# A change to a kernel

A Trainium2 kernel in raw Bass. Each change is traced through the code before it is run; then its result is given, and at the end why.

## The inputs

The reference program's inputs, by name, type and shape:

~~~text
L0_attn_a_x: float32 [4, 1024, 128]
L0_attn_a_w_wave: float32 [128, 24]
L0_attn_a_b_wave: float32 [24]
L0_attn_a_w_query: float32 [128, 128]
L0_attn_a_b_query: float32 [128]
L0_attn_a_key_weight: float32 [16]
L0_attn_a_w_se1: float32 [128, 32]
L0_attn_a_b_se1: float32 [32]
L0_attn_a_w_se2: float32 [32, 128]
L0_attn_a_b_se2: float32 [128]
L0_attn_a_w_out: float32 [128, 128]
L0_attn_b_W_in: float32 [128, 512]
L0_attn_b_W_A: float32 [256, 16]
L0_attn_b_W_B: float32 [256, 16]
L0_attn_b_W_C: float32 [256, 16]
L0_attn_b_W_out: float32 [256, 128]
L0_attn_b_norm_w: float32 [256]
L0_ffn_ln1_g: float32 [128]
L0_ffn_ln1_b: float32 [128]
L0_ffn_w_qkv: float32 [128, 384]
L0_ffn_b_qkv: float32 [384]
L0_ffn_w_o: float32 [128, 128]
L0_ffn_b_o: float32 [128]
L0_ffn_ln2_g: float32 [128]
L0_ffn_ln2_b: float32 [128]
L0_ffn_gate_w: float32 [128, 8]
L0_ffn_gate_b: float32 [8]
L0_ffn_W1: float32 [8, 128, 512]
L0_ffn_b1: float32 [8, 512]
L0_ffn_W2: float32 [8, 512, 128]
L0_ffn_b2: float32 [8, 128]
L1_attn_a_norm_w: float32 [128]
L1_attn_a_skip_w: float32 [256, 128]
L1_attn_a_in_w: float32 [256, 128]
L1_attn_a_conv_w: float32 [256, 4]
L1_attn_a_conv_b: float32 [256]
L1_attn_a_wd1: float32 [64, 256]
L1_attn_a_wd2: float32 [256, 64]
L1_attn_a_wd2_b: float32 [256]
L1_attn_a_wb: float32 [16, 256]
L1_attn_a_wc: float32 [16, 256]
L1_attn_a_A_log: float32 [256, 16]
L1_attn_a_W_D: float32 [256]
L1_attn_a_out_w: float32 [128, 256]
L1_attn_b_norm_w: float32 [128]
L1_attn_b_norm_b: float32 [128]
L1_attn_b_in_w: float32 [512, 128]
L1_attn_b_in_b: float32 [512]
L1_attn_b_conv_w: float32 [256, 1, 4]
L1_attn_b_conv_b: float32 [256]
L1_attn_b_xproj_w: float32 [33, 256]
L1_attn_b_A_log: float32 [16]
L1_attn_b_D: float32 [256]
L1_attn_b_out_w: float32 [128, 256]
L1_attn_b_out_b: float32 [128]
L1_ffn_gate_w: float32 [128, 8]
L1_ffn_gate_b: float32 [8]
L1_ffn_sw1: float32 [1, 128, 256]
L1_ffn_sb1: float32 [1, 256]
L1_ffn_sw2: float32 [1, 128, 128]
L1_ffn_sb2: float32 [1, 128]
L1_ffn_rw1: float32 [8, 128, 256]
L1_ffn_rb1: float32 [8, 256]
L1_ffn_rw2: float32 [8, 128, 128]
L1_ffn_rb2: float32 [8, 128]
L2_attn_a_attention_mask: int32 [4, 256]
L2_attn_a_ln_attn_g: float32 [128]
L2_attn_a_ln_attn_b: float32 [128]
L2_attn_a_Wq: float32 [128, 128]
L2_attn_a_bq: float32 [128]
L2_attn_a_Wk: float32 [128, 128]
L2_attn_a_bk: float32 [128]
L2_attn_a_Wv: float32 [128, 128]
L2_attn_a_bv: float32 [128]
L2_attn_a_ln_conv_g: float32 [128]
L2_attn_a_ln_conv_b: float32 [128]
L2_attn_a_conv_w: float32 [128, 32, 4]
L2_attn_a_conv_b: float32 [128]
L2_attn_a_ln_boom_g: float32 [128]
L2_attn_a_ln_boom_b: float32 [128]
L2_attn_a_Wb: float32 [512, 128]
L2_attn_a_bb: float32 [512]
L2_attn_a_Wu: float32 [128, 512]
L2_attn_a_bu: float32 [128]
L2_attn_b_W_qkv: float32 [384, 128]
L2_attn_b_b_qkv: float32 [384]
L2_attn_b_W_out: float32 [128, 128]
L2_attn_b_b_out: float32 [128]
L2_ffn_router_weight: float32 [16, 128]
L2_ffn_e_bias: float32 [16]
L2_ffn_gate_w: float32 [16, 64, 128]
L2_ffn_up_w: float32 [16, 64, 128]
L2_ffn_down_w: float32 [16, 128, 64]
L2_ffn_sh_gate_w: float32 [128, 128]
L2_ffn_sh_up_w: float32 [128, 128]
L2_ffn_sh_down_w: float32 [128, 128]
L3_attn_a_g_ln: float32 [128]
L3_attn_a_Wq: float32 [128, 128]
L3_attn_a_Wkv: float32 [128, 256]
L3_attn_a_Wo: float32 [128, 128]
L3_attn_b_Wq: float32 [128, 128]
L3_attn_b_Wk: float32 [128, 128]
L3_attn_b_Wv: float32 [128, 128]
L3_attn_b_Wo: float32 [128, 128]
L3_attn_b_Wg: float32 [16, 128]
L3_attn_b_bg: float32 [16]
L3_ffn_Wr: float32 [128, 32]
L3_ffn_br: float32 [32]
L3_ffn_Wg_s: float32 [128, 64]
L3_ffn_bg_s: float32 [64]
L3_ffn_Wu_s: float32 [128, 64]
L3_ffn_bu_s: float32 [64]
L3_ffn_Wd_s: float32 [64, 128]
L3_ffn_bd_s: float32 [128]
L3_ffn_Wg: float32 [32, 128, 64]
L3_ffn_bg: float32 [32, 64]
L3_ffn_Wu: float32 [32, 128, 64]
L3_ffn_bu: float32 [32, 64]
L3_ffn_Wd: float32 [32, 64, 128]
L3_ffn_bd: float32 [32, 128]
~~~

## The kernel

This version passes the check below. Parts that the changes do not touch are left out, as marked.

~~~python
from collections import namedtuple
from contextlib import ExitStack
import concourse.bass as bass
from concourse import mybir
F32 = mybir.dt.float32
BF16 = mybir.dt.bfloat16
I32 = mybir.dt.int32
U32 = mybir.dt.uint32
ALU = mybir.AluOpType
ACT = mybir.ActivationFunctionType
AX = mybir.AxisListType
BATCH, SEQ, C = 4, 1024, 128
TOKENS = BATCH * SEQ
TB = 512
NTB = TOKENS // TB
def semaphores(nc, stage, names):
    return namedtuple("Semaphores", names)(*(nc.alloc_semaphore(f"{stage}_{n}") for n in names.split()))
# ... lines 18 to 22 left out
def norm(nc, name, src, dst, eps, center=True, gain=None, shift=None):
    nt = len(src)
    with ExitStack() as ctx:
        def sb(n, shape):
            return ctx.enter_context(nc.sbuf_tensor(f"{name}_{n}", shape, F32))
# ... lines 28 to 122 left out
def moe(nc, name, kind, h, x, w):
# ... lines 124 to 127 left out
    NT = len(tiles)
    SUB = TB // 128
    has_bias = w.get("bias_a") is not None
    has_down_bias = w.get("down_bias") is not None
    with ExitStack() as ctx:
        def sb(n, shape, dt=F32):
            return ctx.enter_context(nc.sbuf_tensor(f"{name}_{n}", shape, dt))
# ... lines 135 to 161 left out
        rest = sb("rest", [128, SUB, E])
# ... lines 163 to 176 left out
        loads = []
# ... lines 178 to 202 left out
        def _(pool):
# ... lines 204 to 213 left out
            pool.affine_select(out=ident_bf[:], in_=ident_bf[:], compare_op=ALU.not_equal, fill=1.0, base=0,
                               pattern=[[-1, 128]], channel_multiplier=1).then_inc(s.consts, 1)
            for part in range(3):
                rows = sel[32 * part:32 * part + 32]
                pool.affine_select(out=rows, in_=rows, compare_op=ALU.is_ge, fill=0.0, base=0,
                                   pattern=[[128, n_routed], [1, 128]], channel_multiplier=-F).then_inc(s.consts, 1)
                pool.wait_ge(s.consts, n + 2 + 2 * part)
                pool.affine_select(out=rows, in_=rows, compare_op=ALU.is_ge, fill=0.0, base=F - 1,
                                   pattern=[[-128, n_routed], [-1, 128]], channel_multiplier=F).then_inc(s.consts, 1)
                pool.wait_ge(s.consts, n + 3 + 2 * part)
            if kind != "L3":
                pool.affine_select(out=later[:], in_=later[:], compare_op=ALU.is_gt, fill=0.0, base=0,
                                   pattern=[[1, E], [-1, E]], channel_multiplier=0).then_inc(s.consts, 1)
        CONSTS = 10 if kind == "L3" else 12
        @block.tensor
        def _(pe):
            pe.wait_ge(s.consts, CONSTS)
            pe.wait_ge(s.loads, 16 * len(loads))
            with pe.Fori(0, NTB) as b:
# ... lines 233 to 238 left out
                def project(n):
                    t = tiles[n]
                    rows = shared if t < 0 else 128
                    pe.wait_ge(s.gated_ready, b * NT + n + 1)
                    nc.tensor.matmul(gate_ps[0:rows, n % 2, :], sa[:] if t < 0 else wa[:, t, :], hb[:],
                                     start=True, stop=True).then_inc(s.gate, 1)
                    if glu:
                        pe.wait_ge(s.hid1_ready, b * NT + n + 1)
                        nc.tensor.matmul(up_ps[0:rows, n % 2, :], sbb[:] if t < 0 else wb[:, t, :], hb[:],
                                         start=True, stop=True).then_inc(s.up, 1)
# ... lines 249 to 254 left out
                def down(n):
# ... lines 256 to 258 left out
                    last = n == NT - 1
# ... lines 260 to 318 left out
        def _(dve):
# ... lines 320 to 324 left out
            with dve.Fori(0, NTB) as b:
# ... lines 326 to 369 left out
                elif kind == "L3":
# ... lines 371 to 373 left out
                    for q in range(SUB):
                        last = V.max(top8[:, q, :], rt[:, q, :])
                    link(last)
                    dve.nop(nofuse=True)
                    for q in range(SUB):
                        last = V.match_replace(rw[:, q, :], top8[:, q, :], rt[:, q, :], -1.0)
# ... lines 380 to 460 left out
def attention_inputs(nc, name, h, scratch, v_all, w):
    inter, bias = w["interleaved"], w.get("bq") is not None
    with ExitStack() as ctx:
        def sb(n, shape, dt=F32):
            return ctx.enter_context(nc.sbuf_tensor(f"{name}_{n}", shape, dt))
# ... lines 466 to 473 left out
        rest = sb("rest", [128, 2, TB])
# ... lines 475 to 478 left out
        loads = [(wqk[:, 0, :], w["wq"]), (wqk[:, 1, :], w["wk"]), (wv[:], w["wv"])]
# ... lines 480 to 597 left out
def attention(nc, name, scratch, v_all, target, w):
# ... lines 599 to 601 left out
    with ExitStack() as ctx:
        def sb(n, shape, dt=F32):
            return ctx.enter_context(nc.sbuf_tensor(f"{name}_{n}", shape, dt))
# ... lines 605 to 622 left out
        ident = sb("ident", [128, 128])
# ... lines 624 to 628 left out
        on = sb("on", [128, TB])
# ... lines 630 to 633 left out
        stacks = (s.stacks0, s.stacks1)
# ... lines 635 to 646 left out
        NU = len(units(0)) + len(units(1))
# ... lines 648 to 674 left out
        def _(pool):
# ... lines 676 to 688 left out
            pool.affine_select(out=total[:], in_=total[:], compare_op=ALU.not_equal, fill=1.0, base=-DH,
                               pattern=[[-32, 4]], channel_multiplier=1).then_inc(s.consts, 1)
            pool.affine_select(out=ident[:], in_=ident[:], compare_op=ALU.not_equal, fill=1.0, base=0,
                               pattern=[[-1, 128]], channel_multiplier=1).then_inc(s.consts, 1)
            pool.affine_select(out=ident_bf[:], in_=ident_bf[:], compare_op=ALU.not_equal, fill=1.0, base=0,
                               pattern=[[-1, 128]], channel_multiplier=1).then_inc(s.consts, 1)
            if causal:
                pool.affine_select(out=mask_k[:], in_=mask_k[:], compare_op=ALU.is_ge, fill=NEG, base=-384,
                                   pattern=[[1, 896]], channel_multiplier=-1).then_inc(s.consts, 1)
                pool.affine_select(out=mask_q[:], in_=mask_q[:], compare_op=ALU.is_ge, fill=NEG, base=384,
                                   pattern=[[-1, 896]], channel_multiplier=1).then_inc(s.consts, 1)
# ... lines 700 to 722 left out
        def _(pe):
# ... lines 724 to 792 left out
            def project(it, g):
                pe.wait_ge(s.on_ready, it + 2)
                nc.tensor.matmul(y_ps[:], wo[:, g, :], on[:], start=True, stop=True).then_inc(s.y, 1)
# ... lines 796 to 852 left out
        def _(act):
# ... lines 854 to 861 left out
            def half_step(G, z, half, last):
                nu = len(units(half))
                base = G * NU + (len(units(0)) if half else 0)
# ... lines 865 to 886 left out
        def _(dve):
# ... lines 888 to 934 left out
            def half_step(b, g, half, first, last):
                G = b * 4 + g
# ... lines 937 to 972 left out
def project(nc, name, src, outs):
# ... lines 974 to 976 left out
    with ExitStack() as ctx:
        def sb(n, shape):
            return ctx.enter_context(nc.sbuf_tensor(f"{name}_{n}", shape, F32))
# ... lines 980 to 983 left out
        loads = []
# ... lines 985 to 1009 left out
                            mm = nc.tensor.matmul(out_ps[0:o["rows"], m % slots, :],
                                                  weights[0:kr, n, k, 0:o["rows"]], src[k][0:kr, tok],
                                                  start=(k == 0), stop=(k == nk - 1))
                        mm.then_inc(s.product, 1)
        def take(engine, compute):
            engine.sem_inc(s.taken, slots)
            engine.wait_ge(s.loads, 16 * len(loads))
            with engine.Fori(0, BATCH) as b:
                for j in range(2):
                    tok = bass.ds(b * SEQ + j * TB, TB)
                    for n, o in enumerate(outs):
# ... lines 1021 to 1023 left out
                        compute(n, o, o["dst"][0:o["rows"], tok], out_ps[0:o["rows"], m % slots, :]).then_inc(
# ... lines 1025 to 1031 left out
                    return nc.vector.scalar_tensor_tensor(out=dst, in0=ps, scalar=bias[0:o["rows"], n:n + 1],
                                                          in1=dst, op0=ALU.add, op1=ALU.add)
# ... lines 1034 to 1043 left out
def causal_conv(nc, name, tiles, weight, shift):
    nt, taps = len(tiles), 4
    with ExitStack() as ctx:
        def sb(n, shape):
            return ctx.enter_context(nc.sbuf_tensor(f"{name}_{n}", shape, F32))
# ... lines 1049 to 1051 left out
        s = semaphores(nc, name, "loads first chain summed done")
# ... lines 1053 to 1059 left out
        def _(act):
            act.wait_ge(s.loads, 32)
            with act.Fori(0, BATCH) as b:
                tok = bass.ds(b * SEQ, SEQ)
                for t in range(nt):
                    nc.scalar.activation(acc[:, t % 2], tiles[t][:, tok], ACT.Identity, bias=bt[:, t:t + 1],
                                         scale=wt[:, t, taps - 1:taps]).then_inc(s.first, 1)
                for t in range(nt):
                    act.wait_ge(s.summed, b * nt + t + 1)
# ... lines 1069 to 1072 left out
        def _(dve):
            dve.wait_ge(s.loads, 32)
            with dve.Fori(0, BATCH) as b:
                for t in range(nt):
                    dve.wait_ge(s.first, b * nt + t + 1)
# ... lines 1078 to 1085 left out
                    v.then_inc(s.summed, 1)
    release(nc, s)
def pointwise(nc, name, steps):
    s = semaphores(nc, name, "loads step")
    with ExitStack() as ctx:
        scalars, loads = {}, []
# ... lines 1092 to 1117 left out
def grouped_conv(nc, name, h, target, weight, shift):
    with ExitStack() as ctx:
        def sb(n, shape):
            return ctx.enter_context(nc.sbuf_tensor(f"{name}_{n}", shape, F32))
# ... lines 1122 to 1124 left out
        s = semaphores(nc, name, "zeroed loads product taken")
# ... lines 1126 to 1160 left out
def pooled_mix(nc, name, q, k, v, target):
    with ExitStack() as ctx:
        def sb(n, shape, dt=F32):
            return ctx.enter_context(nc.sbuf_tensor(f"{name}_{n}", shape, dt))
        count = sb("count", [128, SEQ], I32)
        inv = sb("inv", [128, SEQ])
        one = sb("one", [128, SEQ])
        t1, t2 = sb("t1", [128, SEQ]), sb("t2", [128, SEQ])
        s = semaphores(nc, name, "consts setup step")
        block = ctx.enter_context(nc.Block())
        @block.gpsimd
        def _(pool):
            pool.iota(count[:], pattern=[[1, SEQ]], base=1, channel_multiplier=0).then_inc(s.consts, 1)
# ... lines 1174 to 1197 left out
def mean_gate(nc, name, xc, gate, w_c):
    with ExitStack() as ctx:
        def sb(n, shape):
            return ctx.enter_context(nc.sbuf_tensor(f"{name}_{n}", shape, F32))
# ... lines 1202 to 1206 left out
        s = semaphores(nc, name, "loads consts c_product c_ready g_product g_ready")
# ... lines 1208 to 1213 left out
            pool.memset(mean[:], 1.0 / 16).then_inc(s.consts, 1)
        @block.tensor
        def _(pe):
            pe.wait_ge(s.loads, 16)
            pe.wait_ge(s.consts, 1)
            with pe.Fori(0, BATCH) as b:
                for j in range(2):
                    tok = bass.ds(b * SEQ + j * TB, TB)
                    pe.wait_ge(s.c_ready, b * 2 + j + 1)
                    pe.nop(nofuse=True)
                    for t in range(2):
                        mm = nc.tensor.matmul(c_ps[:, j, :], wc[:, t, :], xc[t][:, tok], start=(t == 0), stop=(t == 1))
                    mm.then_inc(s.c_product, 1)
                    pe.wait_ge(s.c_ready, b * 2 + j + 3)
                    pe.wait_ge(s.g_ready, b * 2 + j + 1)
                    nc.tensor.matmul(g_ps[:, j, :], mean[:], c[:, j, :], start=True, stop=True).then_inc(s.g_product, 1)
        @block.scalar
        def _(act):
            act.sem_inc(s.c_ready, 2)
            act.sem_inc(s.g_ready, 2)
            with act.Fori(0, BATCH) as b:
                for j in range(2):
                    act.wait_ge(s.c_product, b * 2 + j + 1)
                    nc.scalar.activation(c[:, j, :], c_ps[:, j, :], ACT.Copy).then_inc(s.c_ready, 1)
                    act.wait_ge(s.g_product, b * 2 + j + 1)
                    act.nop(nofuse=True)
                    nc.scalar.activation(gate[:, bass.ds(b * SEQ + j * TB, TB)], g_ps[:, j, :],
                                         ACT.Sigmoid).then_inc(s.g_ready, 1)
    release(nc, s)
# ... lines 1243 to 1254 stand in the diff
        decay = sb("decay", [128, 2, SEQ])
# ... lines 1256 to 1277 stand in the diff
                            pool.wait_ge(s.rows_read, b * (N * R) + n * R + 3)
                        pool.wait_ge(s.state, b * K + k + 1)
# ... lines 1280 to 1300 stand in the diff
                        repeat(b, n + 1)
                    for t in range(NT):
                        k = n * NT + t
                        pe.wait_ge(s.hc_ready, b * K + k + 3)
                        if n == 0:
                            pe.wait_ge(s.y_read, b * NT + t + 1)
                        for j in range(2):
                            mm = nc.tensor.matmul(y_ps[:, t, j, :], ident[:], hc[:, k % 2, j * TB:(j + 1) * TB],
                                                  start=(n == 0), stop=(n == N - 1))
                        mm.then_inc(s.summed, 1)
        @block.scalar
        def _(act):
            act.sem_inc(s.rows_read, 2)
            act.sem_inc(s.y_read, NT)
            if a_log is not None:
                act.wait_ge(s.loads, 16)
                nc.scalar.activation(a_col[:], a_col[:], ACT.Exp).then_inc(s.a_step, 1)
# ... lines 1318 to 1325 stand in the diff
                        act.wait_ge(s.rows, b * (N * R) + m + 1)
                        if r == 0:
                            act.wait_ge(s.hc_ready, b * K + max(n * NT, 1))
                        nc.scalar.activation(to[:, n % 2], row_ps[:, m % 2].rearrange("p j t -> p (j t)"),
                                                 ACT.Copy).then_inc(s.rows_read, 1)
                    if not shared_decay:
                        for t in range(NT):
                            k = n * NT + t
                            act.wait_ge(s.state, b * K + k + 1)
                            act.nop(nofuse=True)
                            nc.scalar.activation(decay[:, k % 2], delta[t][:, bass.ds(b * SEQ, SEQ)], ACT.Exp,
                                                 scale=a_col[:, t, n:n + 1]).then_inc(s.decay_ready, 1)
                for t in range(NT):
                    act.wait_ge(s.summed, b * K + K - NT + t + 3)
# ... lines 1340 to 1345 stand in the diff
            dve.sem_inc(s.hc_ready, 2)
            dve.sem_inc(s.summed, 2)
            with dve.Fori(0, BATCH) as b:
                for n in range(N):
                    for t in range(NT):
                        k = n * NT + t
                        dve.wait_ge(s.bu_ready, b * K + k + 1)
                        if shared_decay:
                            dve.wait_ge(s.rows_read, b * (N * R) + n * R + 5)
                        else:
                            dve.wait_ge(s.rows_read, b * (N * R) + n * R + 4)
                            dve.wait_ge(s.decay_ready, b * K + k + 1)
                        dve.wait_ge(s.hc_ready, b * K + k + 2)
                        nc.vector.tensor_tensor_scan(hs[:], decay[:, n % 2 if shared_decay else k % 2], bu[:, k % 2],
                                                     0.0, ALU.mult, ALU.add).then_inc(s.state, 1)
                        dve.wait_ge(s.state, b * K + k + 3)
                        dve.wait_ge(s.summed, b * K + k + 1)
                        nc.vector.tensor_tensor(hc[:, k % 2], hs[:], cn[:, n % 2], ALU.mult).then_inc(s.hc_ready, 1)
    release(nc, s)
def softplus(nc, name, tiles):
    nt = len(tiles)
    with ExitStack() as ctx:
        a = ctx.enter_context(nc.sbuf_tensor(f"{name}_a", [128, 2, SEQ], F32))
        s = semaphores(nc, name, "a_step done")
        block = ctx.enter_context(nc.Block())
        @block.scalar
        def _(act):
            act.sem_inc(s.done, 2)
            with act.Fori(0, BATCH) as b:
                for t in range(nt):
# ... lines 1376 to 1382 left out
                    for n, step in enumerate(steps):
                        step().then_inc(s.a_step, 1)
                        act.wait_ge(s.a_step, b * (3 * nt) + 3 * t + n + 1)
        @block.vector
        def _(dve):
            with dve.Fori(0, BATCH) as b:
                for t in range(nt):
                    tok = bass.ds(b * SEQ, SEQ)
                    dve.wait_ge(s.a_step, b * (3 * nt) + 3 * t + 3)
# ... lines 1392 to 1394 left out
def clipped_decay(nc, name, rows):
    s = semaphores(nc, name, "clipped step")
    with nc.Block() as block:
        @block.vector
        def _(dve):
            with dve.Fori(0, BATCH) as b:
                r = rows[:, bass.ds(b * SEQ, SEQ)]
                nc.vector.tensor_scalar(r, r, -5.0, 0.0, ALU.max, ALU.min).then_inc(s.clipped, 1)
        @block.scalar
        def _(act):
            with act.Fori(0, BATCH) as b:
                r = rows[:, bass.ds(b * SEQ, SEQ)]
                act.wait_ge(s.clipped, b + 1)
                act.nop(nofuse=True)
                nc.scalar.activation(r, r, ACT.Exp).then_inc(s.step, 1)
                act.wait_ge(s.step, b * 2 + 1)
                act.nop(nofuse=True)
                nc.scalar.activation(r, r, ACT.Exp, scale=-1.0).then_inc(s.step, 1)
    release(nc, s)
def feature_map(nc, name, q, k, scale):
    with ExitStack() as ctx:
        low = ctx.enter_context(nc.sbuf_tensor(f"{name}_low", [128, 2, SEQ], F32))
        s = semaphores(nc, name, "low_ready expd done")
# ... lines 1418 to 1440 left out
def gated_linear_attention(nc, name, q, k, v, gate, y):
    NT = 8
    with ExitStack() as ctx:
        def sb(n, shape):
            return ctx.enter_context(nc.sbuf_tensor(f"{name}_{n}", shape, F32))
# ... lines 1446 to 1456 left out
        s = semaphores(nc, name, "consts rep ks_ready gs_ready kv_ready state qs_ready summed y_read")
        K = NT
        block = ctx.enter_context(nc.Block())
        @block.gpsimd
        def _(pool):
# ... lines 1462 to 1468 left out
            pool.affine_select(out=sel_i[:], in_=sel_i[:], compare_op=ALU.is_ge, fill=0.0, base=0,
                               pattern=[[128, NT], [1, 128]], channel_multiplier=-8).then_inc(s.consts, 1)
            pool.wait_ge(s.consts, 5)
            pool.affine_select(out=sel_i[:], in_=sel_i[:], compare_op=ALU.is_ge, fill=0.0, base=7,
                               pattern=[[-128, NT], [-1, 128]], channel_multiplier=8).then_inc(s.consts, 1)
            pool.affine_select(out=sel_g[:], in_=sel_g[:], compare_op=ALU.is_ge, fill=0.0, base=0,
                               pattern=[[128, NT], [1, 128]], channel_multiplier=-64).then_inc(s.consts, 1)
            pool.wait_ge(s.consts, 7)
            pool.affine_select(out=sel_g[:], in_=sel_g[:], compare_op=ALU.is_ge, fill=0.0, base=63,
                               pattern=[[-128, NT], [-1, 128]], channel_multiplier=64).then_inc(s.consts, 1)
            n = 8
            for h in range(2):
                part = sel_j[:, :, 64 * h:64 * h + 64].rearrange("p t (i j) -> p t i j", i=8)
                pool.affine_select(out=part, in_=part, compare_op=ALU.not_equal, fill=1.0, base=-8 * h,
                                   pattern=[[-16, NT], [0, 8], [-1, 8]], channel_multiplier=1).then_inc(s.consts, 1)
                n += 1
                pool.wait_ge(s.consts, n)
            for i in range(8):
                for t in range(NT):
                    part = sum_j[:, t, 16 * t:16 * t + 16].rearrange("p (h j) -> p h j", h=2)
                    pool.affine_select(out=part, in_=part, compare_op=ALU.not_equal, fill=1.0, base=-8 * i,
                                       pattern=[[-64, 2], [-1, 8]], channel_multiplier=1).then_inc(s.consts, 1)
# ... lines 1491 to 1494 left out
        def _(pe):
            pe.wait_ge(s.consts, CONSTS)
            with pe.Fori(0, BATCH) as b:
                for t in range(NT):
# ... lines 1499 to 1514 left out
                    if t == 0:
                        pe.wait_ge(s.y_read, b + 1)
# ... lines 1517 to 1519 left out
                    mm.then_inc(s.summed, 1)
        @block.scalar
        def _(act):
            act.sem_inc(s.ks_ready, 1)
            act.sem_inc(s.gs_ready, 1)
            act.sem_inc(s.y_read, 1)
            with act.Fori(0, BATCH) as b:
                for t in range(NT):
# ... lines 1528 to 1530 left out
                    nc.scalar.activation(ks[:], rep_ps[:, 0].rearrange("p j t -> p (j t)"), ACT.Copy).then_inc(
                        s.ks_ready, 1)
                    act.wait_ge(s.rep, g * 4 + 3)
                    act.wait_ge(s.state, g + 1)
                    nc.scalar.activation(gs[:, t % 2], rep_ps[:, 2].rearrange("p j t -> p (j t)"), ACT.Copy).then_inc(
                        s.gs_ready, 1)
                act.wait_ge(s.summed, b * K + K + 2)
                act.nop(nofuse=True)
                nc.scalar.activation(y[:, bass.ds(b * SEQ, SEQ)], y_ps[:].rearrange("p j t -> p (j t)"),
                                     ACT.Copy).then_inc(s.y_read, 1)
        @block.vector
        def _(dve):
            dve.sem_inc(s.kv_ready, 1)
            dve.sem_inc(s.state, 2)
            dve.sem_inc(s.qs_ready, 2)
            dve.sem_inc(s.summed, 2)
            with dve.Fori(0, BATCH) as b:
                for t in range(NT):
# ... lines 1549 to 1551 left out
                    dve.wait_ge(s.state, g + 1)
# ... lines 1553 to 1557 left out
                    nc.vector.tensor_tensor_scan(st[:], gs[:, t % 2], kv[:, t % 2], 0.0, ALU.mult,
                                                 ALU.add).then_inc(s.state, 1)
                    dve.wait_ge(s.rep, g * 4 + 4)
                    dve.wait_ge(s.state, g + 3)
                    dve.wait_ge(s.summed, g + 1)
# ... lines 1563 to 1567 left out
def wave_attention_weights(nc, name, h, rows, attn, index, p):
    WH, H, S = 3 * WAVE_HEADS, WAVE_HEADS, SAMPLES
    with ExitStack() as ctx:
        def sb(n, shape, dt=F32):
            return ctx.enter_context(nc.sbuf_tensor(f"{name}_{n}", shape, dt))
# ... lines 1573 to 1575 left out
        ident = sb("ident", [128, 128])
# ... lines 1577 to 1590 left out
        first = sb("first", [128, 1])
# ... lines 1592 to 1594 left out
        s = semaphores(nc, name, "loads consts setup copied products tok_ready written wave_in wave_silu query_in "
                                 "query_silu wave_done env_in env_done exp_in exp_done chain done next_first")
        loads = [(w_wave[:], p["w_wave"]), (w_query[:], p["w_query"]),
                 (b_wave[:], p["b_wave"].partition_broadcast(128)), (b_query[:], p["b_query"].partition_broadcast(128)),
                 (key[:], p["key_weight"].partition_broadcast(128))]
# ... lines 1600 to 1611 left out
        def _(pool):
# ... lines 1613 to 1616 left out
            pool.affine_select(out=ident[:], in_=ident[:], compare_op=ALU.not_equal, fill=1.0, base=0,
                               pattern=[[-1, 128]], channel_multiplier=1).then_inc(s.consts, 1)
# ... lines 1619 to 1653 left out
        def _(dve):
# ... lines 1655 to 1663 left out
            V.memset(first[:], 0.0).then_inc(s.setup, 1)
# ... lines 1665 to 1667 left out
            with dve.Fori(0, BATCH) as b:
                for j in range(2):
# ... lines 1670 to 1679 left out
                    dve.wait_ge(s.products, k + 1)
# ... lines 1681 to 1688 left out
                    for f, (scale, shift) in enumerate(((15.0, 1.0), (16.0, 0.0), (9.5, 0.5))):
                        last = V.tensor_scalar(wave_f[:, f], wave_f[:, f], scale, shift, ALU.mult, ALU.add)
# ... lines 1691 to 1714 left out
                    for q in range(SUBS):
                        last = tt(sc[:, q * H:(q + 1) * H, :], rel[:, q].unsqueeze(1).to_broadcast([128, H, S]),
                                  qk[:, q].unsqueeze(2).to_broadcast([128, H, S]), ALU.mult)
                    link(last)
                    for q in range(SUBS):
                        last = tt(sc[:, q * H:(q + 1) * H, :], sc[:, q * H:(q + 1) * H, :],
# ... lines 1721 to 1724 left out
                    tt(sc[:], sc[:], wide(big[:]), ALU.subtract).then_inc(s.exp_in, 1)
# ... lines 1726 to 1731 left out
                    for q in range(SUBS):
                        last = tt(sc[:, q * H:(q + 1) * H, :], sc[:, q * H:(q + 1) * H, :],
# ... lines 1734 to 1742 left out
                V.tensor_scalar(first[:], first[:], float(SEQ), None, ALU.add).then_inc(s.next_first, 1)
                dve.wait_ge(s.next_first, b + 1)
    release(nc, s)
def wave_gather(nc, name, rows, attn, index, out):
    NT, H, S = TOKENS // 128, WAVE_HEADS, SAMPLES
    with ExitStack() as ctx:
        def sb(n, shape, dt=F32):
            return ctx.enter_context(nc.sbuf_tensor(f"{name}_{n}", shape, dt))
        turn_ps = ctx.enter_context(nc.psum_tensor(f"{name}_turn_ps", [128, 2, 512], F32))
        ident = sb("ident", [128, 128])
# ... lines 1753 to 1755 left out
        s = semaphores(nc, name, "consts idx_ready gathered0 gathered1 weighted summed turned out_ready")
# ... lines 1757 to 1759 left out
        def _(pool):
            pool.memset(ident[:], 0.0).then_inc(s.consts, 1)
            pool.wait_ge(s.consts, 1)
            pool.affine_select(out=ident[:], in_=ident[:], compare_op=ALU.not_equal, fill=1.0, base=0,
                               pattern=[[-1, 128]], channel_multiplier=1).then_inc(s.consts, 1)
            with pool.Fori(0, NT // 2) as i:
                for j in range(2):
                    pool.wait_ge(s.idx_ready, i * 2 + j + 3)
                    pool.wait_ge(s.summed, i * 2 + j + 1)
# ... lines 1769 to 1775 left out
        def _(act):
            act.sem_inc(s.idx_ready, 2)
            act.sem_inc(s.out_ready, 2)
            with act.Fori(0, NT // 2) as i:
                for j in range(2):
                    act.wait_ge(s.summed, i * 2 + j + 1)
# ... lines 1782 to 1784 left out
                for j in range(2):
                    act.wait_ge(s.turned, i * 2 + j + 1)
                    act.nop(nofuse=True)
                    nc.scalar.activation(out[:, bass.ds(i * 256 + j * 128, 128)], turn_ps[:, j, 0:128],
                                         ACT.Copy).then_inc(s.out_ready, 1)
        @block.vector
        def _(dve):
            dve.sem_inc(s.summed, 2)
            with dve.Fori(0, NT // 2) as i:
                for j in range(2):
                    k = i * 2 + j
                    dve.wait_ge(gathered[j], (i + 1) * (16 * S))
                    for n in range(H):
# ... lines 1798 to 1800 left out
                        last = nc.vector.tensor_tensor(view, view, w, ALU.mult)
                    last.then_inc(s.weighted, 1)
                    dve.wait_ge(s.weighted, k + 1)
                    dve.wait_ge(s.out_ready, k + 1)
                    nc.vector.tensor_reduce(acc[:, j, :], vals[:, j].rearrange("p s c -> p c s"), AX.X,
                                            ALU.add).then_inc(s.summed, 1)
        @block.tensor
        def _(pe):
            pe.wait_ge(s.consts, 2)
            with pe.Fori(0, NT // 2) as i:
                for j in range(2):
                    pe.wait_ge(s.summed, i * 2 + j + 3)
                    pe.wait_ge(s.out_ready, i * 2 + j + 1)
                    nc.tensor.transpose(turn_ps[:, j, 0:128], acc[:, j, :], ident[:]).then_inc(s.turned, 1)
    release(nc, s)
def add_tile(nc, name, dst, src):
    s = semaphores(nc, name, "done")
    with nc.Block() as block:
        @block.vector
        def _(dve):
            with dve.Fori(0, 4) as i:
                tok = bass.ds(i * 1024, 1024)
                nc.vector.tensor_tensor(dst[:, tok], dst[:, tok], src[:, tok], ALU.add).then_inc(s.done, 1)
# ... lines 1824 to 1830 left out
        return dict(wr=w["gate_w"], br=w["gate_b"], wa=w["W1"], wd=w["W2"], bias_a=w["b1"],
                    down_bias=w["b2"])
    if kind == "L1":
        return dict(wr=w["gate_w"], br=w["gate_b"],
                    wa=w["rw1"][:, :, 0:128].rearrange("e d f -> d e f"),
                    wb=w["rw1"][:, :, 128:256].rearrange("e d f -> d e f"),
                    wd=w["rw2"].rearrange("e f d -> f e d"),
                    bias_a=w["rb1"][:, 0:128].rearrange("e f -> f e"),
                    bias_b=w["rb1"][:, 128:256].rearrange("e f -> f e"), down_bias=w["rb2"],
# ... lines 1840 to 1842 left out
        return dict(wr=w["router_weight"], br=w["e_bias"],
                    wa=w["gate_w"],
                    wb=w["up_w"], wd=w["down_w"], sa=w["sh_gate_w"], sb=w["sh_up_w"], sd=w["sh_down_w"])
    return dict(wr=w["Wr"], br=w["br"], wa=w["Wg"], wb=w["Wu"],
                wd=w["Wd"].rearrange("(t e) i h -> (e i) t h", e=2),
                bias_a=w["bg"].rearrange("(t e) i -> (e i) t", e=2),
                bias_b=w["bu"].rearrange("(t e) i -> (e i) t", e=2), down_bias=w["bd"],
                sa=w["Wg_s"], sb=w["Wu_s"], sd=w["Wd_s"],
                bias_sa=col(w["bg_s"]), bias_sb=col(w["bu_s"]), bias_sd=col(w["bd_s"]))
def sub_params(a, prefix):
    return {k[len(prefix):]: v for k, v in a.items() if k.startswith(prefix)}
def program(nc, a, x_dram, out_dram, stages):
    with ExitStack() as ctx:
        x = ctx.enter_context(nc.sbuf_tensor("x", [128, TOKENS], F32))
        xn = ctx.enter_context(nc.sbuf_tensor("xn", [128, TOKENS], F32))
        s = semaphores(nc, "io", "loaded stored")
# ... lines 1859 to 1864 left out
        for n in stages:
# ... lines 1866 to 1879 left out
                    add_tile(nc, f"r{n}", x, xn)
                    norm(nc, f"nb{n}", [xn], [h], 1e-5, gain=p["ln2_g"], shift=p["ln2_b"])
                    moe(nc, f"m{n}", "L0", h, x, moe_weights("L0", p))
            if n == 0:
                p = sub_params(a, "L0_attn_a_")
                norm(nc, f"n{n}", [x], [xn], 1e-5)
                with ExitStack() as inner:
                    tile = lambda m, r=128: inner.enter_context(nc.sbuf_tensor(f"{m}{n}", [r, TOKENS], F32))
                    o = tile("o")
                    rows = nc.dram_tensor("rows", (TOKENS, C), F32, kind="Internal").ap()
                    with ExitStack() as weights:
                        attn = weights.enter_context(nc.sbuf_tensor(
                            "wave_attn", [128, TOKENS // 128, WAVE_HEADS, SAMPLES], F32))
                        index = weights.enter_context(nc.sbuf_tensor(
                            "wave_index", [128, TOKENS // 128, SAMPLES], I32))
                        wave_attention_weights(nc, f"w{n}", xn, rows, attn, index, p)
                        wave_gather(nc, f"g{n}", rows, attn, index, o)
                    se1, se = tile("se1", 32), tile("se")
                    project(nc, f"p1{n}", [o], [dict(dst=se1, func=ACT.Silu, w=[p["w_se1"]], bias=p["b_se1"])])
                    project(nc, f"p2{n}", [se1], [dict(dst=se, func=ACT.Sigmoid, w=[p["w_se2"]], bias=p["b_se2"])])
                    pointwise(nc, f"e{n}", [(o, o, se, ALU.mult)])
                    project(nc, f"po{n}", [o], [dict(dst=se, func=ACT.Silu, w=[p["w_out"]])])
                    add_tile(nc, f"r{n}", x, se)
            if n == 2:
                p = sub_params(a, "L0_attn_b_")
                norm(nc, f"n{n}", [x], [xn], 1e-5)
                with ExitStack() as inner:
                    tile = lambda m, r=128: inner.enter_context(nc.sbuf_tensor(f"{m}{n}", [r, TOKENS], F32))
                    u, z = [tile("u0"), tile("u1")], [tile("z0"), tile("z1")]
                    cut = lambda m: [p["W_in"][:, 128 * m:128 * m + 128]]
# ... lines 1910 to 1920 stand in the diff
            if n == 4:
                p = sub_params(a, "L1_attn_a_")
                norm(nc, f"n{n}", [x], [xn], 1e-5)
                with ExitStack() as inner:
                    tile = lambda m, r=128: inner.enter_context(nc.sbuf_tensor(f"{m}{n}", [r, TOKENS], F32))
                    xc, dl, u = ([tile(f"{m}{r}") for r in range(2)] for m in ("xc", "dl", "u"))
                    norm(nc, f"na{n}", [xn], [u[0]], 1e-5, center=False, gain=p["norm_w"])
                    half = lambda m: slice(128 * m, 128 * m + 128)
                    project(nc, f"p{n}", [u[0]], [dict(dst=xc[m], w=[p["in_w"][:, half(m)]]) for m in range(2)])
                    causal_conv(nc, f"c{n}", xc, p["conv_w"], p["conv_b"])
                    project(nc, f"pd{n}", xc, [dict(dst=u[0], w=[p["wd1"][half(m), :] for m in range(2)])])
                    project(nc, f"pe{n}", [u[0]], [dict(dst=dl[m], w=[p["wd2"][:, half(m)]], bias=p["wd2_b"][half(m)])
                                                  for m in range(2)])
# ... lines 1934 to 1942 stand in the diff
                                           for m in range(2)])
                    norm(nc, f"nb{n}", [xn], [dl[0]], 1e-5, center=False, gain=p["norm_w"])
                    project(nc, f"ps{n}", [dl[0]], [dict(dst=xc[m], func=ACT.Silu, w=[p["skip_w"][:, half(m)]])
                                                    for m in range(2)])
                    pointwise(nc, f"g{n}", [(u[m], u[m], xc[m], ALU.mult) for m in range(2)] + [(x, x, xn, ALU.add)])
                    project(nc, f"po{n}", u, [dict(dst=x, add=True, w=[p["out_w"][half(m), :] for m in range(2)])])
            if n == 14:
                p = sub_params(a, "L3_attn_b_")
                norm(nc, f"n{n}", [x], [xn], 1e-5)
                with ExitStack() as inner:
                    tile = lambda m, r=128: inner.enter_context(nc.sbuf_tensor(f"{m}{n}", [r, TOKENS], F32))
                    q, k, v, gate = tile("q"), tile("k"), tile("v"), tile("gate", 16)
                    project(nc, f"p{n}", [xn], [dict(dst=q, w=[p["Wq"]]), dict(dst=k, w=[p["Wk"]]),
                                                dict(dst=v, w=[p["Wv"]])])
                    project(nc, f"pg{n}", [xn], [dict(dst=gate, func=ACT.Sigmoid, w=[p["Wg"]], bias=p["bg"])])
                    feature_map(nc, f"f{n}", q, k, float(DH) ** -0.5)
                    gated_linear_attention(nc, f"l{n}", q, k, v, gate, q)
                    project(nc, f"po{n}", [q], [dict(dst=x, add=True, w=[p["Wo"]])])
            if n == 6:
                p = sub_params(a, "L1_attn_b_")
                norm(nc, f"n{n}", [x], [xn], 1e-5)
                with ExitStack() as inner:
                    tile = lambda m: inner.enter_context(nc.sbuf_tensor(f"{m}{n}", [128, TOKENS], F32))
                    h, xc, z = tile("h"), [tile("xc0"), tile("xc1")], [tile("z0"), tile("z1")]
                    norm(nc, f"na{n}", [xn], [h], 1e-5, gain=p["norm_w"], shift=p["norm_b"])
                    cut = lambda m: dict(w=[p["in_w"][:, 128 * m:128 * m + 128]], bias=p["in_b"][128 * m:128 * m + 128])
                    project(nc, f"p{n}", [h], [dict(dst=xc[m], **cut(m)) for m in range(2)])
                    project(nc, f"pz{n}", [h], [dict(dst=z[m], func=ACT.Silu, **cut(2 + m)) for m in range(2)])
                    causal_conv(nc, f"c{n}", xc, p["conv_w"], p["conv_b"])
# ... lines 1972 to 2074 left out
~~~

## The check

Each version is built for the chip and then run in the instruction-level simulator with its race detector on. The run must end, and the outputs must be finite and agree with the reference within bounds. A version can fail by a data race, a semaphore race, a deadlock, NaN or inf, wrong values, a read of memory that it has not written, or a refusal by the build. The simulator fills memory that was never written with NaN and refuses most reads of bytes that still belong to an earlier tile.

## Change 1, to the kernel above

~~~diff
--- before.py
+++ after.py
@@ -1243,12 +1243,19 @@
 def selective_scan(nc, name, u, b_rows, c_rows, y, delta=None, a_log=None, decay_rows=None):
     N, NT = 16, 2
     shared_decay = decay_rows is not None
+    sources = [b_rows, c_rows] + ([decay_rows] if shared_decay else [])
+    rows_of, stack = [r for r, _, _ in sources], [t for _, _, t in sources]
+    R = len(sources)
     with ExitStack() as ctx:
         def sb(n, shape, dt=F32):
             return ctx.enter_context(nc.sbuf_tensor(f"{name}_{n}", shape, dt))
         row_ps = ctx.enter_context(nc.psum_tensor(f"{name}_row_ps", [128, 2, 2, TB], F32))
         y_ps = ctx.enter_context(nc.psum_tensor(f"{name}_y_ps", [128, NT, 2, TB], F32))
         ident = sb("ident", [128, 128])
+        split_all = sb("split", [128, 3, SEQ], BF16)
+        rest_all = sb("rest", [128, SEQ])
+        split, rest = ([t[base:base + N] for _, base, _ in sources] for t in (split_all, rest_all))
+        pick = sb("pick", [3 * N, N], BF16)
         a_col = sb("a_col", [128, NT, N])
         bn = sb("bn", [128, 2, SEQ])
         cn = sb("cn", [128, 2, SEQ])
@@ -1256,22 +1263,51 @@
         bu = sb("bu", [128, 2, SEQ])
         hs = sb("hs", [128, SEQ])
         hc = sb("hc", [128, 2, SEQ])
-        s = semaphores(nc, name, "loads consts a_step rows rows_read decay_ready bu_ready state hc_ready summed y_read")
-        R = 3 if shared_decay else 2
+        s = semaphores(nc, name, "loads consts a_step part1 rest_ready part2 part3 stacked "
+                                 "rows rows_read decay_ready bu_ready state hc_ready summed y_read")
         K = N * NT
+        SPLIT_AT = (3, 5, 7)[:R]
         block = ctx.enter_context(nc.Block())
         @block.sync
         def _(sp):
             if a_log is not None:
                 sp.dma_start(a_col[:], a_log.rearrange("(t p) n -> p t n", p=128)).then_inc(s.loads, 16)
+            with sp.Fori(0, BATCH) as b:
+                for r in range(R):
+                    sp.wait_ge(s.part3, b * R + r + 2)
+                    for i in range(3):
+                        sp.dma_start(stack[r][i * N:(i + 1) * N, bass.ds(b * SEQ, SEQ)],
+                                     split[r][:, i, :]).then_inc(s.stacked, 16)
         @block.gpsimd
         def _(pool):
             pool.memset(ident[:], 0.0).then_inc(s.consts, 1)
             pool.wait_ge(s.consts, 1)
             pool.affine_select(out=ident[:], in_=ident[:], compare_op=ALU.not_equal, fill=1.0, base=0,
                                pattern=[[-1, 128]], channel_multiplier=1).then_inc(s.consts, 1)
-            with pool.Fori(0, BATCH) as b:
+            pool.memset(pick[:], 0.0).then_inc(s.consts, 1)
+            for i in range(3):
+                pool.wait_ge(s.consts, 3 + i)
+                pool.affine_select(out=pick[:], in_=pick[:], compare_op=ALU.not_equal, fill=1.0, base=-i * N,
+                                   pattern=[[-1, N]], channel_multiplier=1).then_inc(s.consts, 1)
+            pool.sem_inc(s.rest_ready, 1)
+            pool.sem_inc(s.part3, 1)
+            def split_rows(b, r):
+                m = b * R + r
+                pool.wait_ge(s.part1, m + 1)
+                pool.wait_ge(s.part3, m + 1)
+                pool.nop(nofuse=True)
+                nc.gpsimd.tensor_tensor(rest[r], rows_of[r][:, bass.ds(b * SEQ, SEQ)], split[r][:, 0, :],
+                                        ALU.subtract).then_inc(s.rest_ready, 1)
+                pool.wait_ge(s.part2, m + 1)
+                pool.wait_ge(s.rest_ready, m + 2)
+                nc.gpsimd.tensor_tensor(split[r][:, 2, :], rest[r], split[r][:, 1, :],
+                                        ALU.subtract).then_inc(s.part3, 1)
+            for r in range(R):
+                split_rows(0, r)
+            def products(b, last):
                 for n in range(N):
+                    if not last and n in SPLIT_AT:
+                        split_rows(b + 1, SPLIT_AT.index(n))
                     for t in range(NT):
                         k = n * NT + t
                         if t == 0:
@@ -1280,21 +1316,24 @@
                         pool.nop(nofuse=True)
                         nc.gpsimd.tensor_tensor(bu[:, k % 2], u[t][:, bass.ds(b * SEQ, SEQ)], bn[:, n % 2],
                                                 ALU.mult).then_inc(s.bu_ready, 1)
+            with pool.Fori(0, BATCH - 1) as b:
+                products(b, last=False)
+            products(BATCH - 1, last=True)
         @block.tensor
         def _(pe):
-            pe.wait_ge(s.consts, 2)
+            pe.wait_ge(s.consts, 6)
             def repeat(b, n):
-                sources = [b_rows, c_rows] + ([decay_rows] if shared_decay else [])
-                for r, rows in enumerate(sources):
+                for r in range(R):
                     m = n * R + r
                     pe.wait_ge(s.rows_read, b * (N * R) + m + 1)
                     pe.nop(nofuse=True)
                     for j in range(2):
                         mm = nc.tensor.matmul(row_ps[:, m % 2, j, :],
-                                              ident[0:N, n:n + 1].to_broadcast([N, 128]),
-                                              rows[:, bass.ds(b * SEQ + j * TB, TB)], start=True, stop=True)
+                                              pick[:, n:n + 1].to_broadcast([3 * N, 128]),
+                                              stack[r][:, bass.ds(b * SEQ + j * TB, TB)], start=True, stop=True)
                     mm.then_inc(s.rows, 1)
             with pe.Fori(0, BATCH) as b:
+                pe.wait_ge(s.stacked, (b + 1) * (16 * 3 * R))
                 repeat(b, 0)
                 for n in range(N):
                     if n + 1 < N:
@@ -1318,8 +1357,21 @@
                 act.wait_ge(s.a_step, 1)
                 nc.scalar.activation(a_col[:], a_col[:], ACT.Copy, scale=-1.0).then_inc(s.a_step, 1)
                 act.wait_ge(s.a_step, 2)
-            with act.Fori(0, BATCH) as b:
+            def split_rows(b, r, first=False):
+                m = b * R + r
+                if not first:
+                    act.wait_ge(s.stacked, m * (16 * 3))
+                act.nop(nofuse=True)
+                nc.scalar.activation(split[r][:, 0, :], rows_of[r][:, bass.ds(b * SEQ, SEQ)],
+                                     ACT.Copy).then_inc(s.part1, 1)
+                act.wait_ge(s.rest_ready, m + 2)
+                nc.scalar.activation(split[r][:, 1, :], rest[r], ACT.Copy).then_inc(s.part2, 1)
+            for r in range(R):
+                split_rows(0, r, first=r == 0)
+            def batch(b, last):
                 for n in range(N):
+                    if not last and n in SPLIT_AT:
+                        split_rows(b + 1, SPLIT_AT.index(n))
                     targets = [bn, cn] + ([decay] if shared_decay else [])
                     for r, to in enumerate(targets):
                         m = n * R + r
@@ -1340,6 +1392,9 @@
                     act.nop(nofuse=True)
                     nc.scalar.activation(y[t][:, bass.ds(b * SEQ, SEQ)], y_ps[:, t].rearrange("p j t -> p (j t)"),
                                          ACT.Copy).then_inc(s.y_read, 1)
+            with act.Fori(0, BATCH - 1) as b:
+                batch(b, last=False)
+            batch(BATCH - 1, last=True)
         @block.vector
         def _(dve):
             dve.sem_inc(s.state, 2)
@@ -1910,11 +1965,14 @@
                     project(nc, f"p{n}", [xn], [dict(dst=u[m], func=ACT.Silu, w=cut(m)) for m in range(2)])
                     project(nc, f"pz{n}", [xn], [dict(dst=z[m], func=ACT.Sigmoid, w=cut(2 + m)) for m in range(2)])
                     pointwise(nc, f"e{n}", [(u[m], u[m], z[m], ALU.mult) for m in range(2)])
-                    rows = dict(A=z[0], B=z[1], C=xn)
-                    project(nc, f"pr{n}", u, [dict(dst=rows[c], w=[p["W_" + c][0:128, :], p["W_" + c][128:256, :]])
+                    stacks = z[0][0:48].bitcast(BF16), z[1][0:48].bitcast(BF16)
+                    rows = dict(A=(z[0][64:80], 64, stacks[0][:, 0:TOKENS]),
+                                B=(z[0][96:112], 96, stacks[0][:, TOKENS:2 * TOKENS]),
+                                C=(z[1][64:80], 64, stacks[1][:, 0:TOKENS]))
+                    project(nc, f"pr{n}", u, [dict(dst=rows[c][0], w=[p["W_" + c][0:128, :], p["W_" + c][128:256, :]])
                                               for c in "ABC"])
-                    clipped_decay(nc, f"d{n}", rows["A"][0:16])
-                    selective_scan(nc, f"s{n}", u, rows["B"][0:16], rows["C"][0:16], u, decay_rows=rows["A"][0:16])
+                    clipped_decay(nc, f"d{n}", rows["A"][0])
+                    selective_scan(nc, f"s{n}", u, rows["B"], rows["C"], u, decay_rows=rows["A"])
                     norm(nc, f"nb{n}", u, u, 1.1920929e-07, center=False, gain=p["norm_w"])
                     project(nc, f"po{n}", u, [dict(dst=x, add=True, w=[p["W_out"][128 * m:128 * m + 128, :]
                                                                         for m in range(2)])])
@@ -1934,9 +1992,11 @@
                     softplus(nc, f"sp{n}", dl)
                     pointwise(nc, f"e{n}", [(u[m], dl[m], xc[m], ALU.mult) for m in range(2)])
                     with ExitStack() as rows_ctx:
-                        rows = {c: rows_ctx.enter_context(nc.sbuf_tensor(f"rows_{c}{n}", [16, TOKENS], F32))
-                                for c in "bc"}
-                        project(nc, f"pr{n}", xc, [dict(dst=rows[c], w=[p["w" + c][half(m), :] for m in range(2)])
+                        both = rows_ctx.enter_context(nc.sbuf_tensor(f"rows{n}", [128, TOKENS], F32))
+                        stacks = both[0:48].bitcast(BF16)
+                        rows = dict(b=(both[64:80], 64, stacks[:, 0:TOKENS]),
+                                    c=(both[96:112], 96, stacks[:, TOKENS:2 * TOKENS]))
+                        project(nc, f"pr{n}", xc, [dict(dst=rows[c][0], w=[p["w" + c][half(m), :] for m in range(2)])
                                                   for c in "bc"])
                         selective_scan(nc, f"s{n}", u, rows["b"], rows["c"], u, delta=dl, a_log=p["A_log"])
                     pointwise(nc, f"f{n}", [(u[m], xc[m], p["W_D"][half(m)], u[m], ALU.mult, ALU.add)
~~~

### Trace

1. The hunks in order.
- H1: adds `sources`, `rows_of`, `stack`, `R`; SBUF `split_all` [128,3,SEQ] bf16, `rest_all` [128,SEQ] fp32, `pick` [48,16] bf16; views `split`, `rest` at `base:base+16`.
- H2: semaphores `part1 rest_ready part2 part3 stacked`; SP loop of DMAs `split[r]` to `stack[r]`; Pool builds `pick` (`consts`), seeds `rest_ready` and `part3`, gains `split_rows` and `products`.
- H3: Pool loop peeled; PE waits `consts` 6 and `stacked`; `row_ps` matmuls use `pick` and `stack[r]`.
- H4: ACT gains `split_rows`, `batch`.
- H5: ACT loop peeled.
- H6: stage 2: A, B, C move to `z[0][64:80]`, `z[0][96:112]`, `z[1][64:80]`; stacks in partitions 0:48.
- H7: stage 4: tensor `both` holds rows and stacks.

2. Sources. Stage 2 order is B (base 96), C (base 64), A (base 64), R=3. So `split[1]` and `split[2]` are the same bytes, as are `rest[1]` and `rest[2]`. Stage 4 has b (64), c (96), R=2, no aliasing. In both, `rows_of[r]`, `split[r]`, `rest[r]` start on one partition, 64 or 96, so each Pool `tensor_tensor` has equal input starts. The aliasing needs ordering, traced in steps 5 and 6.

3. `consts`. Identity memset 1, select 2, `pick` memset 3, selects 4, 5, 6 behind waits `3 + i` = 3, 4, 5. Could the wait for 3 be met early? Only three increments precede it, so all are done. PE's 6 is the total. The select fills 1 where p − j − 16i = 0, so `pick[p, n]` is 1 at p = n, n+16, n+32: the matmul sums three bf16 parts of row n. Both operands are bf16, 48 partitions from 0. Three parts carry about 24 bits, which matches fp32.

4. Chain for one m = b·R + r. ACT part 0 gives `part1` = m+1. Pool waits `part1` m+1 and `part3` m+1 (seed 1 plus m earlier parts), writes `rest`, `rest_ready` = m+2. ACT waits m+2, writes part 1, `part2` = m+1. Pool waits `part2` m+1 and `rest_ready` m+2, writes part 2, `part3` = m+2. SP waits `b * R + r + 2` = m+2, which follows `part2` and `part1` through Pool's waits, and issues three DMAs. m=0: 1, 2, 1, 2. m=11: 12, 13, 12, 13. The seeds are issued before any engine increment of those semaphores can exist, since Pool is the only incrementer.

5. Overwrite of `rest`. At m=2 Pool writes `rest[2]`, read at m=1 by ACT (part 1) and Pool (part 2). `pool.wait_ge(s.part3, m + 1)` = 3 is the completion of part 2 of m=1, itself behind `part2` ≥ 2. Closed by that wait.

6. Overwrite of `split`. ACT at m waits `s.stacked, m * (16 * 3)`. All DMAs share one semaphore; the Trainium skill, DMA: Bandwidth & Descriptors, warns that a later DMA's increments can fill a count meant for an earlier one. Can DMAs of m or later be in flight at that wait? They need `part3` ≥ m+2, which needs ACT's part 0 of m, issued after the wait. So 48m is the full count of all DMAs that can exist: m=1 48, m=2 96, m=11 528. This orders the DMA reads of `split[1]` before the m=2 write. Pool's reads of parts 0 and 1 at m−1 precede `part3`, which precedes those DMAs. Part 1 and part 2 writes of m follow `part1` of m, hence the same wait. The aliasing is ordered.

7. PE's wait `(b + 1) * (16 * 3 * R)`: R=3 gives 144, 288, 432, 576. Can DMAs of batch b+1 be in flight while this wait is pending? They follow ACT's `split_rows(b + 1, 0)` at n=3 of batch b, which ACT reaches after `act.wait_ge(s.rows, ...)` for n=0..2 of batch b; those increments come from `repeat(b, 0)` onward, after PE's wait. So the wait is met by exactly the (b+1)·R·3 DMAs and the later increments are ordered behind it. Conversely ACT's wait at m=(b+1)R is the same value, already met. `stack[r]` columns `b * SEQ` are each written once and read only after this wait.

8. Deadlock, R=3, b=0. ACT at n=3 waits `stacked` 144 (met), then `rest_ready` 5. Pool must reach n=3, finishing products of n=2: for t=0 `rows_read` ≥ 2·3+3 = 9, which is seed 2 plus 7 copies; ACT has made 9. `state` waits k+1 = 5, 6 need 3 and 4 scans, k ≤ 3 (n ≤ 1), whose `rows_read` ≥ 8 is met, `hc_ready` and `summed` come from earlier k. PE: `repeat(0, 3)` precedes the sums of n=2; its third row m=11 waits `rows_read` 12 = ten copies, which ACT gives only after the split. Does Pool depend on sums of n=2? It needs scan k=3 only, which waits `hc_ready` 5 (hc of k=2), which waits `summed` 3 (sum of k=0), issued after `repeat(0, 1)`. No cycle. Pool then waits `part2`, given by ACT right after. At n=5, ACT waits `stacked` 192, from SP after `part3` 5, given by Pool at n=3. With R=2, ACT issues the decays of n=2 before n=3, and scan k=3 needs only `decay_ready` 4. Every wait is met. Peeled last batch: b=3 as a Python integer, no splits; totals R·4 on ACT, Pool and SP agree.

9. Callers. Stacks: `z[0][0:48]` as bf16 is [48, 8192]; halves 0:4096 and 4096:8192 are disjoint, and partitions 0:48 do not meet 64:80 or 96:112. `z` was read last by `pointwise`, an earlier block. `both` at 64:80 and 96:112 is written by `project` before ACT reads; its partitions 0:48 are written by DMA before PE reads. The 16 partitions at 80:96 are never read. `xn` is no longer overwritten in stage 2, which no printed line depends on.

10. `project` now copies `out_ps[0:rows]` to `o["dst"][0:rows, tok]`, partitions 0..15 to 64..79 or 96..111. The source is PSUM, the destination starts on a quadrant boundary; the Trainium skill, VectorE: DVE Perf Modes, lists the start-partition refusal for SBUF inputs only. How `rows` and `compute` are formed lies in lines left out. Pool's fp32 − bf16 subtraction with bf16 output: the Trainium skill does not say more than that the ordinary path computes in fp32. The DMAs are bf16 to bf16, no cast, legal on SP, contiguous 2 KiB rows.

11. Space. Stage 4: x, xn 32 KiB, six tiles 96, `both` 16 in place of two 16 KiB tensors: 144. Scan: `bn cn decay bu hc` 40, `hs` 4, new 6+4, small items under 1: about 199 KiB, against about 205 before. Stage 2 has four tiles and grows by 10 KiB. PSUM is unchanged at 8 banks.

12. Weighing. No fault follows from the printed lines. The riskiest new access is ACT's write of `split[2][:, 0, :]` over the bytes of `split[1]` while DMAs read them, closed by `act.wait_ge(s.stacked, m * (16 * 3))`; next is the shared `stacked` count, closed in steps 6 and 7. Residual risk lies with the build and the partition shift. The version is forecast to pass.

Verdict before the run: it passes the check (chance of passing: 66 in 100).

### Result

The version failed with a data race.

~~~text
RaceCondition: Serialization hazard (Pool instruction with Q7 core 6 reading SBUF partitions 96-111 then Pool instruction with Q7 core 0 reading SBUF partitions 96-111): the earlier instruction is Pool instruction #1183 and engine Pool is only synchronized with Pool instructions through #1181 when the current instruction issues; two Q7 cores both reading, or both writing, the same 16 SBUF partitions at the same time can corrupt data and hang the Pool engine (seen on trn2 hardware). Make the Pool engine wait for the earlier instruction's completion before it issues the current one.
Earlier instruction:
I-13534 :  PL TensorTensor out=[dt.float32@s2_bu_set+1024:[[2048, 128], [1, 1024]]] in=[dt.float32@u12_set:R[Pool_tmp_13507][[4096, 128], [1, 1024]], dt.float32@s2_bn_set:[[2048, 128], [1, 1024]]] op=AluOpType.mult  update:S[s2_bu_ready]++1
Current instruction:
I-13544 :  PL TensorTensor out=[dt.float32@s2_rest_set+98304:[[1024, 16], [1, 1024]]] in=[dt.float32@z02_set:R[Pool_tmp_13551][[4096, 16], [1, 1024]], dt.bfloat16@s2_split_set+294912:[[3072, 16], [1, 1024]]] op=AluOpType.subtract  update:S[s2_rest_ready]++1
~~~

## Trying a fix

Q7 cores are counted from an operand's start partition. I-13534, the product at n=2, t=1, starts at partition 0, so core 6 reads 96-111. I-13544, the `rest[r]` subtraction for base 96 (98304 = 96 x 1024), reads those partitions with core 0. Change 1's `split_rows(b + 1, SPLIT_AT.index(n))` runs at n=3 without waiting for that product: `part1` and `part3` do not cover it, and `state` at k=5 vouches only for scans through k=3. Base 64 has the same hazard with core 4. The way back is open too: the next product waits for `rows_read` and `state`, not for the `part3` subtraction. A repair must wait for completion both ways; moving rows to partition 0 would collide with the stacks.

~~~diff
--- before.py
+++ after.py
@@ -1303,4 +1303,5 @@
                 nc.gpsimd.tensor_tensor(split[r][:, 2, :], rest[r], split[r][:, 1, :],
                                         ALU.subtract).then_inc(s.part3, 1)
+                pool.wait_ge(s.part3, m + 2)
             for r in range(R):
                 split_rows(0, r)
@@ -1308,4 +1309,5 @@
                 for n in range(N):
                     if not last and n in SPLIT_AT:
+                        pool.wait_ge(s.bu_ready, b * K + n * NT)
                         split_rows(b + 1, SPLIT_AT.index(n))
                     for t in range(NT):
~~~

Before a split, Pool has issued b*K + n*NT products, and DVE's `k + 1` waits show `bu_ready` unseeded, so the first wait covers them all. With its seed, `part3` reaches m + 2 at the end of that split. Both waits concern Pool's own earlier instructions, so they add no cycle and later increments follow them. Space is unchanged. The main risk is a fault elsewhere, in the partition shift or values, that the early stop hid. Chance of passing: 85 in 100.

The patched version passed the check.

The run confirms that the patched version passes; it was not run on a chip. The patch cures the fault and keeps the change whole. It gives up overlap between Pool's products and the splits. Neither hunk ran alone. At startup the added `part3` wait orders little new: the first product's `rows_read` wait already follows all R splits through `stacked` and PE. No further printed place needs mending.

## Why change 1 failed

The rule is the one in the message: two Pool instructions whose operands start on different partitions can put two Q7 cores on the same 16 partitions, and reading alone is enough. The Trainium skill, GPSIMD Engine Reference, says that consecutive Pool instructions are no barrier between cores.

Before the change the products in the loop all spanned 128 partitions from 0, so each partition stayed with one core and this rule asked for no wait between them. The message reports corruption and hangs on trn2.

The trace in hindsight. No step looked at Pool's own neighbours inside `products`. Step 2 noted that the operands "start on one partition, 64 or 96, so each Pool `tensor_tensor` has equal input starts" and stopped at single instructions. Steps 4 to 6 ordered accesses by bytes only. Step 8 visited Pool at n=3 for deadlock alone, although its `state` counts, carried to k=5, leave products k=4 and k=5 not known complete there.

The printed code showed it: a 16-partition instruction starting at 96 follows a 128-partition product with no wait on `bu_ready`. The passing `moe` puts a `consts` wait after each second select on `sel[32 * part:32 * part + 32]`, though the rule asks for none between disjoint parts.

Step 12's "No fault follows from the printed lines" is false. The deciding counts of steps 4, 6 and 7 hold.

When a change leaves two Pool compute instructions whose operands, both read or both written, cover the same partitions from different starts, check that the later one issues only after an explicit drain or a wait, direct or through another engine, that implies the earlier one's completion. This holds whichever of the two comes first, and even when they touch different tensors or both only read.
